# A change to a kernel

A Trainium2 kernel in raw Bass. Each change is traced through the code before it is run; then its result is given, and at the end why.

## The inputs

The reference program's inputs, by name, type and shape:

~~~text
L0_attn_x: float32 [1, 2048, 128]
L0_attn_W_in: float32 [2564, 128]
L0_attn_dw_weight: float32 [256, 4]
L0_attn_dw_bias: float32 [256]
L0_attn_W_out: float32 [128, 256]
L0_attn_skip: float32 [256]
L0_attn_dt_bias: float32 [4]
L0_attn_theta_raw: float32 [4, 128]
L0_attn_k_raw: float32 [4, 128]
L0_ffn_router_w: float32 [128, 8]
L0_ffn_router_b: float32 [8]
L0_ffn_sw1: float32 [128, 256]
L0_ffn_sb1: float32 [256]
L0_ffn_sw2: float32 [256, 128]
L0_ffn_sb2: float32 [128]
L0_ffn_rw1: float32 [8, 128, 256]
L0_ffn_rb1: float32 [8, 256]
L0_ffn_rw2: float32 [8, 256, 128]
L0_ffn_rb2: float32 [8, 128]
~~~

## The kernel

This version passes the check below. Parts that the changes do not touch are left out, as marked.

~~~python
from contextlib import ExitStack
import concourse.bass as bass
from concourse import mybir
F32 = mybir.dt.float32
ALU = mybir.AluOpType
ACT = mybir.ActivationFunctionType
AX = mybir.AxisListType
T, DM = 2048, 128
NH, HD, NS = 4, 64, 128
DI = NH * HD
TAPS = 4
NE, NX, HF = 8, 9, 256
TS = 128
GT = 4
NT, NG = T // TS, T // (TS * GT)
KP = GT * NH
GC = GT * TS
# ... lines 18 to 32 left out
UNITS = tuple((g, 0, GT) for g in range(NG - 1)) + ((NG - 1, 0, GT // 2), (NG - 1, GT // 2, GT))
EARLY, LAST = NG - 1, NG
# ... lines 35 to 43 left out
A_STATS, A_XN, A_XNT, A_ROUTER, A_WEIGHTS, A_ADDS = KP - 2, KP - 1, KP, KP + 1, KP + 3, KP + 4
# ... lines 45 to 49 left out
(F_STATS, F_XN, F_XNT, F_LOGITS, F_EXP, F_LOG1P, F_ROWS, F_BCAST, F_LOG, F_SCAN, F_CENTRE) = (
# ... lines 51 to 58 left out
def build(nc, x, w_inT, dw_wT, dw_bT, w_outT, skipT_in, dt_bias, theta_rawT, k_rawT,
          router_w, router_b, sw1, sb1T, sw2, sb2, rw1, rb1T, rw2, rb2, out):
    ctx = ExitStack()
    with ctx:
        def sb(name, *shape, dtype=F32):
            return ctx.enter_context(nc.sbuf_tensor(name, list(shape), dtype))
        def sem(name):
            return ctx.enter_context(nc.semaphore(name))
        winT = sb("winT", DM, 2 * DI + NH + 4 * NH * NS)
        taps = sb("taps", DM, TAPS, DI)
        biasu = sb("biasu", 128, 2)
        woT = sb("woT", 128, 2, DM)
        skipT = sb("skipT", 128, 2)
        dtbb = sb("dtbb", 128, NH)
        theta = sb("theta", NS, NH)
        avec = sb("avec", NS, NH)
        kvec = sb("kvec", NS, NH)
        sgt = sb("sgt", NS, 4 * NH)
        rw = sb("rw", DM, NE)
        rb = sb("rb", 128, NE)
        w1 = sb("w1", DM, NX, HF)
        b1 = sb("b1", 128, NX, 2)
        w2 = sb("w2", 128, NX, 2, DM)
        b2 = sb("b2", NX, DM)
        ident = sb("ident", 128, 128)
        before = sb("before", 128, NE, NE)
        causal = sb("causal", TS, TS)
        ones = sb("ones", 128, 1)
        keep = sb("keep", NS, KP * MID)
        eps_l2 = sb("eps_l2", 128, 1)
        mhalf = sb("mhalf", 128, 8)
        xr = [sb(f"xr{i}", 128, GT, DM) for i in range(3)]
        xn = sb("xn", 128, GT, DM)
        xnTs = [sb(f"xnT{i}", DM, HALO + GC) for i in range(2)]
# ... lines 93 to 98 stand in the diff
        ab = sb("ab", NS, 2 * PC)
        DTN = 1
        szT = sb("szT", 128, 2, GC)
        uT = sb("uT", 128, 2, GC)
        us = sb("us", 128, GT, DI)
        pr = sb("pr", NS, 4 * PC)
        hist = sb("hist", NS, RING * ST)
        start = sb("start", NS, ST)
        tp = sb("tp", NS, 2 * ST)
        tf = [sb(f"tf{i}", 128, GT * NE * NE) for i in range(2)]
        dtr = tf[1][0:KP, 0:TS]
        lraw, lx, le, lp0, lp1 = (tf[0][:, i * KP:(i + 1) * KP] for i in range(5))
        lp = [lp0, lp1]
        sqs = sb("sqs", NS, 2 * 4 * TS)
        squares = lambda t, i: t[:, i * 4 * TS:(i + 1) * 4 * TS].rearrange("p (j t) -> p j t", j=4)
        sq = [squares(sqs, 0), squares(sqs, 1), squares(hist, 0), squares(hist, 1), squares(hist, 2)]
        NSQ = len(sq)
        mm = [sb(f"mm{i}", NS, 4, 2, TS) for i in range(2)]
        big = sb("big", 128, 16 * 2 * TS)
        part = lambda i: big[:, i * 2 * TS:(i + 1) * 2 * TS].rearrange("p (i t) -> p i t", i=2)
        wt = [part(i) for i in range(8)]
        vt = [sb(f"vt{i}", NS, 2, TS) for i in range(2)]
        vts = [part(8 + i) for i in range(8)]
        gtm = sb("gtm", TS, 8 * TS)
        gts = [gtm[:, i * TS:(i + 1) * TS] for i in range(8)]
        rrow = sb("rrow", 128, 2, TS)
        nsq = sb("nsq", 128, 2, NH)
        rinv = sb("rinv", 128, 2, NH)
# ... lines 127 to 140 left out
        xnT2 = sb("xnT2", DM, GC)
# ... lines 142 to 159 left out
        RR = bank("RR")
# ... lines 161 to 167 left out
        ln_var, ln_rstd, ln_xn = sem("ln_var"), sem("ln_rstd"), sem("ln_xn")
        h_ready, h_free = sem("h_ready"), sem("h_free")
# ... lines 170 to 181 left out
        r_done, tail_done, rts_done, rt_done, z_done, y1_done, op_done, x2_done, xi_done = (sem(s) for s in
            ("r_done", "tail_done", "rts_done", "rt_done", "z_done", "y1_done", "op_done", "x2_done",
# ... lines 184 to 187 left out
        def coef2(f, kind, second):
            slot = MID + 1 + second if f else MID - second
            return view(ab, kind * PC + slot, (SL, KP), (2 if f else -2, DS))
        c1 = lambda f, second: coef2(f, 1 - f, second)
# ... lines 192 to 197 left out
        def fill_part(fill_op, scratch, i0, n, part):
            row = lambda f, comp, out: view(pr, comp * 2 * PC + (MID + 2 * i0 + out if f else MID - 2 * i0 - out),
                                            (SL, 2 * KP), (2 if f else -2, n))
            coef = lambda f, kind: view(ab, kind * PC + (MID + 1 + 2 * i0 if f else MID - 2 * i0),
# ... lines 202 to 206 left out
            if what == 1:
                fill_op(row(f, f, 1), row(f, f, 0), tmp(f), ALU.subtract)
# ... lines 209 to 216 left out
        LN1, LN2 = 0, 1
        def ln_index(kind, g):
            if kind == LN1:
                return max(2 * g - 1, 0)
            return 2 * g + 2 if g < NG - 1 else NG + g
        acc_before = lambda u, e: NX * (GT * UNITS[u][0] + UNITS[u][1]) + e * (UNITS[u][2] - UNITS[u][1])
        whole = lambda u: u < EARLY
        banks_of = lambda u: GV if u == EARLY else YY
        hh_of = lambda u, n: hh[n % 2] if whole(u) else hh_half[n % 2]
        USE = {}
        def plan(*name):
            USE[name] = len(USE)
        def plan_early(g, k):
            if k == F_XNT:
                plan("xnT", g)
# ... lines 232 to 242 left out
        for g in range(NG):
            for k in range(MID_STEPS):
# ... lines 245 to 255 left out
                else:
                    if k == A_XNT:
                        plan("xnT2", EARLY)
                    if k == A_ROUTER:
                        plan("router", EARLY)
                    if k >= A_ROUTER:
                        plan("hidden", EARLY, k - A_ROUTER)
            if g + 1 < NG:
                plan("u", g + 1, 1)
                plan("z", g + 1, 1)
                plan("xnT2", g)
# ... lines 267 to 273 left out
        for e in range(A_IN_LOOP, NE):
            plan("hidden", EARLY, e)
        plan("xnT2", LAST)
        plan("w9T", EARLY)
        plan("hidden", EARLY, NE)
        plan("router", LAST)
        for e in range(NX):
            if e == NE:
                plan("w9T", LAST)
            plan("hidden", LAST, e)
        h_read_of = lambda *name: USE[name] + 1
        @block.sync
        def _(sp):
            xv = x.rearrange("o (g c t) d -> (o g) t c d", g=NG, c=GT)
            ov = out.rearrange("o (g c t) d -> (o g) t c d", g=NG, c=GT)
            def dma_x(g):
                if g >= 3:
                    sp.wait_ge(st_out, 16 * (g - 2))
                sp.dma_start(xr[g % 3][:], xv[g]).then_inc(ld_x[g], 16)
# ... lines 293 to 316 left out
            for u, (g, c0, c1) in enumerate(UNITS):
                sp.wait_ge(acc, acc_before(u, NX))
                sp.dma_start(ov[g][:, c0:c1], xr[g % 3][:, c0:c1]).then_inc(st_out, 16)
                if g + 3 < NG:
                    dma_x(g + 3)
            sp.wait_ge(st_out, 16 * len(UNITS))
        LD_S, LD_U, LD_W, LD_F = 3 * 16, 2 * 16, 4 * 16, 11 * 16
        @block.tensor
        def _(pe):
            uses = [0]
            def h_bank(*name):
                n = USE[name]
# ... lines 329 to 333 left out
            def norm_T(kind, g):
                pe.wait_ge(ln_xn, ln_index(kind, g) + 1)
                hb = h_bank("xnT" if kind == LN1 else "xnT2", g)
                for c in range(*(UNITS[g][1:] if kind == LN2 else (0, GT))):
                    last = pe.transpose(hb[:, c * TS:(c + 1) * TS], xn[:, c, :], ident[:])
                last.then_inc(h_ready, 1)
            def front_early(g, k):
                if k == F_XNT:
                    norm_T(LN1, g)
                if k == F_LOGITS:
                    pe.wait_ge(h_free, h_read_of("xnT", g))
                    hb = h_bank("logits", g)
                    for c in range(GT):
                        last = pe.matmul(hb[:, NH * c:NH * c + NH],
                                         xnTs[g % 2][:, HALO + c * TS:HALO + (c + 1) * TS],
                                         winT[:, COL_DT:COL_DT + NH], start=True, stop=True)
                    last.then_inc(h_ready, 1)
                if k == F_ROWS:
                    pe.wait_ge(dt_done, g + 1)
                    hb = h_bank("rows", g)
                    pe.transpose(hb[0:KP, 0:TS], dtts[g % 2][:], ident[:]).then_inc(h_ready, 1)
                if 0 <= k - F_BCAST < NH:
                    h = k - F_BCAST
                    pe.wait_ge(h_free, h_read_of("rows", g))
                    hb = h_bank("bcast", g, h)
                    for c in range(GT):
                        row = NH * c + h
                        last = pe.matmul(hb[:, c * TS:(c + 1) * TS], ident[0:KP, row:row + 1].broadcast_to([KP, 128]),
                                         dtr, start=True, stop=True)
                    last.then_inc(h_ready, 1)
            def front_late(g, what, i):
# ... lines 365 to 385 left out
                last.then_inc(h_ready, 1)
            def router(u):
                pe.wait_ge(h_free, h_read_of("xnT2", u))
                hb = h_bank("router", u)
                for c in range(*UNITS[u][1:]):
                    last = pe.matmul(hb[:, NE * c:NE * c + NE], xnT2[:, c * TS:(c + 1) * TS], rw[:],
                                     start=True, stop=True)
                last.then_inc(h_ready, 1)
            def router_T(u):
                pe.wait_ge(w9_done, u + 1)
                hb = h_bank("w9T", u)
                for c in range(*UNITS[u][1:]):
                    last = pe.transpose(hb[0:NX, c * TS:(c + 1) * TS], w9[:, c, :], ident[:])
                last.then_inc(h_ready, 1)
            def hidden(u, e):
                if whole(u):
                    for i in range(2):
                        hb = h_bank("hidden", u, e, i)
                        pe.matmul(hb[:], w1[:, e, i * 128:(i + 1) * 128], xnT2[:], start=True, stop=True)\
                            .then_inc(h_ready, 1)
                else:
                    hb = h_bank("hidden", u, e)
                    if e == 0:
                        pe.wait_ge(h_free, h_read_of("xnT2", u))
                    cols = slice(UNITS[u][1] * TS, UNITS[u][2] * TS)
                    for i in range(2):
                        last = pe.matmul(hb[:, i * 2 * TS:(i + 1) * 2 * TS], w1[:, e, i * 128:(i + 1) * 128],
                                         xnT2[:, cols], start=True, stop=True)
                    last.then_inc(h_ready, 1)
            def expert_out(u, e):
                pe.wait_ge(h_free, h_read_of("hidden", u, e, 1) if whole(u) else h_read_of("hidden", u, e))
                g, c0, c1 = UNITS[u]
                n = u * NX + e
                h = hh_of(u, n)
                if e >= 2:
                    pe.wait_ge(acc, acc_before(u, e - 1))
                elif u == EARLY:
                    pe.wait_ge(gm_done, NT * NH)
                    pe.wait_ge(vt_done, NT * NH)
                yb = banks_of(u)[n % 2]
                for c in range(c0, c1):
                    to = slice((c - c0) * TS, (c - c0 + 1) * TS)
                    for i in range(2):
                        last = pe.matmul(yb[:, to], h[:, i, to], w2[:, e, i, :],
                                         start=(i == 0), stop=(i == 1 and e != NE))
                    if e == NE:
                        last = pe.matmul(yb[:, to], w9T[:, c * TS:(c + 1) * TS], b2[:], start=False, stop=True)
                last.then_inc(y_ready, 1)
            def proj(q):
                g, k = divmod(q, KP)
                c, h = divmod(k, NH)
                if q >= 2:
                    pe.wait_ge(mul_done, q - 1)
                b = BC[q % 2]
                xt = xnTs[g % 2][:, HALO + c * TS:HALO + (c + 1) * TS]
                for j in range(4):
                    col = COL_BC + h * 4 * NS + (0, 2, 1, 3)[j] * NS
                    last = pe.matmul(b[:, j * TS:(j + 1) * TS], winT[:, col:col + NS], xt, start=True, stop=True)
                last.then_inc(bc_ready, 1)
            def sums(tile):
                q = NH * tile
                hb = h_bank("sums", tile)
                pe.wait_ge(sq_done, q + NH)
                for i in range(2):
# ... lines 450 to 452 left out
                last.then_inc(h_ready, 1)
# ... lines 454 to 464 left out
            def norms_back(tile):
# ... lines 466 to 469 left out
                last.then_inc(h_ready, 1)
            def norms_C(tile):
# ... lines 472 to 476 left out
                last.then_inc(h_ready, 1)
            def tail(tile):
                pe.wait_ge(ub_done, tile + 1)
                pe.wait_ge(vt_done, NH * (tile + 1))
                if tile:
                    pe.wait_ge(z_done, tile)
# ... lines 483 to 524 left out
            for k in range(MID_STEPS):
                front_early(0, k)
# ... lines 527 to 533 left out
            for g in range(NG):
                for k in range(MID_STEPS):
# ... lines 536 to 553 left out
                    if g + 1 < NG:
                        front_early(g + 1, k)
# ... lines 556 to 558 left out
                    else:
                        if k == A_XNT:
                            norm_T(LN2, EARLY)
                        if k == A_ROUTER:
                            router(EARLY)
                        if k >= A_ROUTER:
                            hidden(EARLY, k - A_ROUTER)
                        if k > A_ROUTER:
                            expert_out(EARLY, k - A_ROUTER - 1)
                if g + 1 < NG:
                    front_late(g + 1, "u", 1)
                    front_late(g + 1, "z", 1)
                    norm_T(LN2, g)
# ... lines 572 to 575 left out
                            router_T(g)
                        hidden(g, e)
                        if e:
                            expert_out(g, e - 1)
                    expert_out(g, NE)
            for e in range(A_IN_LOOP, NE):
                hidden(EARLY, e)
                expert_out(EARLY, e - 1)
            norm_T(LN2, LAST)
            router_T(EARLY)
            hidden(EARLY, NE)
            expert_out(EARLY, NE - 1)
            router(LAST)
            hidden(LAST, 0)
            expert_out(EARLY, NE)
            for e in range(1, NX):
                if e == NE:
                    router_T(LAST)
                hidden(LAST, e)
                expert_out(LAST, e - 1)
            expert_out(LAST, NE)
        @block.scalar
        def _(act):
            uses = [0]
            def h_read(*name):
                n = USE[name]
                assert n == uses[0]
                uses[0] += 1
# ... lines 604 to 609 stand in the diff
                    xt = xnTs[g % 2]
                    if g:
                        act.wait_ge(h_free, h_read_of("xnT", g - 1))
                        act.activation(xt[:, 0:HALO], xnTs[(g - 1) % 2][:, GC:GC + HALO], ACT.Copy)
                    act.activation(xt[:, HALO:HALO + GC], hb[:], ACT.Copy).then_inc(h_free, 1)
                if k == F_LOGITS:
                    hb = h_read("logits", g)
                    act.activation(lraw, hb[:, 0:KP], ACT.Copy).then_inc(h_free, 1)
                if k == F_EXP:
                    act.wait_ge(dt_e, g + 1)
                    act.activation(le, lx, ACT.Exp).then_inc(dt_exp, 1)
                if k == F_ROWS:
                    hb = h_read("rows", g)
                    act.activation(dtr, hb[0:KP, 0:TS], ACT.Copy).then_inc(h_free, 1)
                if 0 <= k - F_BCAST < NH:
                    h = k - F_BCAST
                    hb = h_read("bcast", g, h)
                    if h == 0 and g:
                        act.wait_ge(de_done, g)
                        act.wait_ge(fill, FILL_OPS * g)
                    act.activation(den_of(h), hb[:].rearrange("p (c f t) -> p c f t", c=GT, f=2), ACT.Identity,
                                   bias=kvec[:, h:h + 1], scale=avec[:, h:h + 1])
                    act.activation(view(ab, DTN + h * SL, (NH * SL, GT), (1, TS)), by_tile(hb[:]), ACT.Copy)\
                        .then_inc(h_free, 1)
                if k == F_LOG:
                    act.wait_ge(den_done, NH * (g + 1))
                    act.activation(lden[:], lden[:], ACT.Ln, bias=1.0).then_inc(ln_den, 1)
            def inverse_den(g):
# ... lines 638 to 640 left out
                act.activation(powers(PC), logs, ACT.Exp, scale=-1.0).then_inc(inv_den, 1)
            def running_den(g):
                act.activation(powers(0), logs, ACT.Exp).then_inc(de_done, 1)
            def front_late(g, what, i):
# ... lines 645 to 648 left out
                if what == "u":
                    if g:
                        act.wait_ge(op_done, before)
                    for j in range(2):
                        last = act.activation(uT[:, j, tiles], by_half(hb)[:, j, :], ACT.Silu, bias=biasu[:, j:j + 1])
# ... lines 654 to 673 left out
            def pair(q):
# ... lines 675 to 678 left out
                if q >= NSQ:
                    act.wait_ge(h_ready, h_read_of("sums", (q - NSQ) // NH))
# ... lines 681 to 695 left out
            def norms_copy(tile):
# ... lines 697 to 699 left out
                act.activation(nsq[:], view(hb, 0, (TS, 2), (32, NH)), ACT.Identity, bias=eps_l2[:]).then_inc(h_free, 1)
# ... lines 701 to 712 left out
            def norm2(u):
                hb = h_read("xnT2", u)
                g, c0, c1 = UNITS[u]
                if 0 < u < LAST:
                    act.wait_ge(y_ready, NX * u)
                act.activation(xnT2[:, c0 * TS:c1 * TS], hb[:, c0 * TS:c1 * TS], ACT.Copy).then_inc(h_free, 1)
            def router_read(u):
                hb = h_read("router", u)
                g, c0, c1 = UNITS[u]
                act.activation(lg[:, c0:c1], hb[:, c0 * NE:c1 * NE].rearrange("p (c e) -> p c e", e=NE), ACT.Copy)\
                    .then_inc(h_free, 1)
            def router_exp(u):
                g, c0, c1 = UNITS[u]
                act.wait_ge(lg_c, u + 1)
                act.activation(el[:, c0:c1], ls[:, c0:c1], ACT.Exp).then_inc(el_done, 1)
            def router_T(u):
                hb = h_read("w9T", u)
                cols = slice(UNITS[u][1] * TS, UNITS[u][2] * TS)
                act.activation(w9T[:, cols], hb[0:NX, cols], ACT.Copy).then_inc(h_free, 1)
            def gelus(u, e):
                n = u * NX + e
                h = hh_of(u, n)
                hb = h_read("hidden", u, e, 0) if whole(u) else h_read("hidden", u, e)
                if n >= 2:
                    act.wait_ge(y_ready, n - 1)
                if whole(u):
                    act.activation(h[:, 0, :], hb[:], ACT.Gelu, bias=b1[:, e, 0:1]).then_inc(h_free, 1)
                    hb = h_read("hidden", u, e, 1)
                    act.activation(h[:, 1, :], hb[:], ACT.Gelu, bias=b1[:, e, 1:2]).then_inc(h_free, 1)
                else:
                    for i in range(2):
                        last = act.activation(h[:, i, :], hb[:, i * 2 * TS:(i + 1) * 2 * TS], ACT.Gelu,
                                              bias=b1[:, e, i:i + 1])
# ... lines 746 to 751 stand in the diff
                front_early(0, k)
            inverse_den(0)
            running_den(0)
            act.wait_ge(ld_w, LD_W)
            for i in range(2):
                for what in ("u", "z", "us"):
                    front_late(0, what, i)
            for n in range(CHUNKS):
                convert(0, n)
            for g in range(NG):
                for k in range(MID_STEPS):
                    if k < KP:
                        pair(KP * g + k)
                    if 0 <= k - COPIES < KP:
                        vt_copy(KP * g + k - COPIES)
                    for tile in due(g, k - 1, NORMS):
                        norms_copy(tile)
                    for tile in due(g, k - 1, NORMS_C):
                        norms_C_copy(tile)
                    for tile in due(g, k - 1, SUMS):
                        sums_copy(tile)
# ... lines 773 to 783 stand in the diff
                            router_read(EARLY)
                            router_exp(EARLY)
                        if k - 1 >= A_ROUTER:
                            gelus(EARLY, k - 1 - A_ROUTER)
                    if g + 1 < NG:
                        if k == F_INV:
                            inverse_den(g + 1)
                        if k == F_DEN:
                            running_den(g + 1)
# ... lines 793 to 798 stand in the diff
                    for e in range(NX):
                        if e == NE:
                            router_T(g)
                        gelus(g, e)
                        if e == 0:
                            router_exp(g)
                        for n, last in CONV_AFTER:
                            if e == last:
# ... lines 807 to 812 stand in the diff
            router_read(LAST)
            for e in range(NX):
                if e == NE:
                    router_T(LAST)
                gelus(LAST, e)
                if e == 0:
                    router_exp(LAST)
        @block.vector
        def _(dve):
            chain = [0]
            def link(ins):
                chain[0] += 1
                ins.then_inc(dve_chain, 1)
                dve.wait_ge(dve_chain, chain[0])
            def norm_stats(kind, u):
                g, c0, c1 = UNITS[u] if kind == LN2 else (u, 0, GT)
                xg = xr[g % 3]
                if kind == LN1:
                    dve.wait_ge(ld_x[g], 16)
# ... lines 832 to 861 stand in the diff
                                           lraw.rearrange("p (c h) -> p c h", c=GT),
                                           view(dtbb, 0, (0, GT), (1, NH)), ALU.add))
                    dve.tensor_scalar(lx, lx, 0.0, None, ALU.min).then_inc(dt_e, 1)
                if k == F_LOG1P:
                    dve.wait_ge(dt_exp, g + 1)
                    link(dve.tensor_scalar(le, le, E_MAX, None, ALU.min))
                    link(dve.tensor_scalar(lp[0], le, 1.0 / 9, None, ALU.mult))
                    for i, m in enumerate(range(8, 0, -1)):
                        c = (1.0 if m % 2 else -1.0) / m
                        link(dve.scalar_tensor_tensor(out=lp[(i + 1) % 2], in0=lp[i % 2], scalar=c, in1=le,
                                                      op0=ALU.add, op1=ALU.mult))
                    if g >= 2:
                        dve.wait_ge(ub_done, GT * (g - 1))
                    dve.tensor_scalar(dtts[g % 2][:], lp[0], DT_MIN, DT_MAX, ALU.max, ALU.min).then_inc(dt_done, 1)
                if 1 <= k - F_BCAST < 1 + NH:
                    h = k - F_BCAST - 1
                    dve.wait_ge(h_free, h_read_of("bcast", g, h))
                    dve.tensor_tensor(den_of(h), den_of(h), view(ab, DTN + h * SL, (NH * SL, GT), (MID, 2), (1, MID)),
                                      ALU.mult).then_inc(den_done, 1)
                if 0 <= k - F_SCAN < F_CENTRE - F_SCAN:
                    dve.wait_ge(ln_den, g + 1)
                    f = k - F_SCAN
                    run = view(lden, KP * MID if f else KP * MID - 1, (1 if f else -1, KP * MID))
                    dve.tensor_tensor_scan(run, keep[:], run, 0.0, ALU.mult, ALU.add if f else ALU.subtract)\
                        .then_inc(lcum, 1)
            def beta(g):
                dve.wait_ge(inv_den, g + 1)
# ... lines 889 to 914 left out
            def matrices(g, part):
                def after(n):
                    dve.wait_ge(mat_d, MAT_OPS * g + n)
                if part == 0:
                    dve.wait_ge(ab_done, g + 1)
                    if g:
                        dve.wait_ge(wv_done, KP * g)
                        dve.wait_ge(h_ready, h_read_of("sums", GT * g - 1))
                    for f in range(2):
                        dve.tensor_tensor(scr(f, 0), c1(f, 0), c2(f, 0), ALU.mult).then_inc(mat_d, 1)
                    dve.tensor_tensor(scr_x(1), c1(1, 1), c2(1, 0), ALU.mult).then_inc(mat_d, 1)
                if part == 1:
# ... lines 927 to 931 left out
                    for f in range(2):
                        after(4 + f)
                        dve.tensor_tensor(scr(f, 0), c1(f, 1), scr(f, 1), ALU.mult).then_inc(mat_d, 1)
                    after(6)
                    dve.tensor_tensor(scr_x(1), c2(1, 1), entry(1, "x", "x"), ALU.mult).then_inc(mat_d, 1)
                if part == 2:
                    for f in range(2):
                        after(7 + f)
                        dve.scalar_tensor_tensor(out=entry(f, "x", "v"), in0=scr(f, 0), scalar=-1.0, in1=c1(f, 0),
                                                 op0=ALU.mult, op1=ALU.subtract).then_inc(mat_d, 1)
# ... lines 942 to 997 left out
            def state_sum(tile):
# ... lines 999 to 1001 left out
                dve.tensor_tensor(zz[:], xi[tile % 2][:], RR[:].rearrange("p (i d) -> p i d", i=2), ALU.add)\
                    .then_inc(z_done, 1)
            def state(tile):
                k = NH * (tile % GT)
                dve.wait_ge(tr_done, tile // GT + 1)
                dve.wait_ge(z_done, tile)
# ... lines 1008 to 1021 left out
            def residual(tile):
                dve.wait_ge(op_done, tile + 1)
                xg = xr[(tile // GT) % 3][:, tile % GT, :]
                dve.tensor_tensor(xg, OO[:, 2 * TS:2 * TS + DM], xg, ALU.add).then_inc(x2_done, 1)
                g, c = divmod(tile, GT)
                if c and (g, c) != UNITS[LAST][:2]:
                    dve.wait_ge(x2_done, tile)
                    dve.bn_stats(stats[:, c - 1, :], xr[(tile // GT) % 3][:, c - 1, :])
            def router_max(u):
                g, c0, c1 = UNITS[u]
                at, n = slice(c0, c1), c1 - c0
                dve.wait_ge(h_free, h_read_of("router", u))
                link(dve.tensor_tensor(lg[:, at], lg[:, at], view(rb, 0, (0, n), (1, NE)), ALU.add))
                link(dve.tensor_reduce(lm[:, at], lg[:, at], AX.X, ALU.max))
                dve.tensor_tensor(ls[:, at], lg[:, at], view(lm, c0, (1, n), (0, NE)), ALU.subtract).then_inc(lg_c, 1)
            def router_stage(u, stage):
                g, c0, c1 = UNITS[u]
                at, n = slice(c0, c1), c1 - c0
                if stage:
                    dve.wait_ge(router_d, (ROUTER_STAGES - 1) * u + stage)
                lj = view(lg, c0 * NE, (NE, n), (0, NE), (1, NE))
                li = view(lg, c0 * NE, (NE, n), (1, NE), (0, NE))
# ... lines 1044 to 1062 left out
                if stage == 7:
                    if 0 < u < LAST:
                        dve.wait_ge(acc, acc_before(u, 0))
                    dve.memset(w9[:, at, NE:NX], 1.0)
                    dve.tensor_tensor(w9[:, at, 0:NE], selw[:, at], view(einv, c0, (1, n), (0, NE)), ALU.mult)\
                        .then_inc(w9_done, 1)
            def add_expert(u, e, c):
                g, c0, c1 = UNITS[u]
                n = u * NX + e
                if c == c0:
                    dve.wait_ge(y_ready, n + 1)
                if e == 0 and c == c0:
                    dve.wait_ge(w9_done, u + 1)
                yb = banks_of(u)[n % 2]
                if e:
                    dve.wait_ge(acc, acc_before(u, e - 1) + c - c0 + 1)
                xg = xr[g % 3][:, c, :]
                dve.scalar_tensor_tensor(out=xg, in0=yb[:, (c - c0) * TS:(c - c0 + 1) * TS], scalar=w9[:, c, e:e + 1],
                                         in1=xg, op0=ALU.mult, op1=ALU.add).then_inc(acc, 1)
            def add_half(u, e):
                for c in range(*UNITS[u][1:]):
                    add_expert(u, e, c)
            def between(g, slot):
                if g and slot < ROUTER_STAGES:
                    router_stage(g - 1, slot)
                if slot == SKIP_SLOT:
                    skip_gate(g)
                e, c = divmod(slot - EXPERT_SLOT, EXPERT_SLOTS)
                if g and 0 <= e < NX and c < GT:
                    add_expert(g - 1, e, c)
                n, late = divmod(slot - FILL_SLOT, EXPERT_SLOTS)
                if 0 <= n < 4 and late < 2:
                    if n == 0 and late == 0:
                        dve.wait_ge(conv, CHUNKS * g + FILLS[0][1] // CHUNK)
                    fill_part(fill_op, mm, *FILLS[0], 2 * n + late)
            dve.memset(ones[:], 1.0)
            dve.memset(mhalf[:], -0.5)
            dve.memset(eps_l2[:], EPS_L2)
            dve.memset(xnTs[0][:, 0:HALO], 0.0)
            identity_states()
            dve.memset(view(de, MID, (SL, 2 * KP), (1, 1)), 1.0)
            dve.memset(keep[:], 1.0).then_inc(cst, 1)
            dve.wait_ge(cst, 1)
            dve.memset(view(keep, 0, (MID, KP), (1, 1)), 0.0).then_inc(cst, 1)
            dve.wait_ge(cst, 2)
            front_early(0, F_STATS)
            dve.wait_ge(prep_a, 1)
            link(dve.tensor_scalar(sgt[:, 2 * NH:], sgt[:, 2 * NH:], 1.0, None, ALU.add))
            link(dve.reciprocal(sgt[:, 2 * NH:], sgt[:, 2 * NH:]))
            dve.tensor_scalar(kvec[:], sgt[:, 3 * NH:], K_MAX, None, ALU.mult)
# ... lines 1113 to 1119 stand in the diff
            last.then_inc(taps_done, 1)
            for k in range(F_XNT, MID_STEPS):
                front_early(0, k)
            beta(0)
            alpha(0)
            for part in range(3):
                matrices(0, part)
            for g in range(NG):
                for i in range(DS):
                    step_products(i)
                    between(g, 2 * i)
                    step_sums(g, i)
                    between(g, 2 * i + 1)
                for i0, n in FILLS[1:]:
                    dve.wait_ge(conv, CHUNKS * g + (i0 + n) // CHUNK)
                    for part in range(8):
                        fill_part(fill_op, mm, i0, n, part)
                dve.wait_ge(fill, FILL_OPS * (g + 1))
                for k in range(MID_STEPS):
                    for tile in due(g, k, STATE_SUM):
                        if tile % GT < GT - 1:
                            state_sum(tile)
                    if k < KP:
                        pair(KP * g + k)
                    for tile in due(g, k, OUT):
                        residual(tile)
                    for tile in due(g, k, TILE_OUT):
                        tile_out(tile)
                    if k < KP:
                        products(KP * g + k)
                    if 0 <= k - MASK < KP:
                        causal_g(KP * g + k - MASK)
                    for tile in due(g, k, STATE):
                        if tile:
                            state(tile)
                    if g + 1 < NG:
                        front_early(g + 1, k)
                        if k == F_BETA:
                            beta(g + 1)
                        if k == F_ALPHA:
                            alpha(g + 1)
                    else:
# ... lines 1162 to 1169 stand in the diff
                            for stage in range(ROUTER_STAGES):
                                router_stage(EARLY, stage)
                        if k == B_STATS:
                            dve.wait_ge(x2_done, NT)
                            norm_stats(LN2, LAST)
                        if k >= A_ADDS:
                            add_half(EARLY, k - A_ADDS)
                if g + 1 < NG:
                    dve.wait_ge(x2_done, GT * (g + 1))
# ... lines 1179 to 1189 stand in the diff
            for stage in range(4):
                router_stage(LAST, stage)
            for e in range(NE - 1, NX):
                add_half(EARLY, e)
            for stage in range(4, ROUTER_STAGES):
                router_stage(LAST, stage)
            for e in range(NX):
                add_half(LAST, e)
        @block.gpsimd
        def _(pool):
            chain = [0]
            def link(ins):
                chain[0] += 1
                ins.then_inc(pool_chain, 1)
                pool.wait_ge(pool_chain, chain[0])
            def rstd_of(n, c0=0, c1=GT):
# ... lines 1206 to 1212 stand in the diff
                if g:
                    link(pool.tensor_copy(edge[:, :, 0:NH], edge[:, :, KP:KP + NH]))
                pool.tensor_copy(edge[:, 0:2, NH:], view(p, TS, (SL, 2), (2 * SL, KP)))
                link(pool.tensor_tensor(edge[:, 2:4, NH:], view(p, W0 + TS, (SL, 2), (2 * SL, KP)),
                                        view(d, PC + TS, (0, 2), (SL, KP)), ALU.mult))
                link(pool.tensor_tensor(ew[:], edge[:, 2:4, 0:KP], view(d, 0, (0, 2), (SL, KP)), ALU.mult))
                first = lambda o: view(p, o, (0, 2), (2 * SL, KP))
                y = edge[:, 0:2, 0:KP]
                pool.tensor_tensor(tra[:, 0], first(W0 + SL), y, ALU.mult)
                pool.tensor_tensor(tra[:, 1], first(SL), ew[:], ALU.mult)
                pool.tensor_tensor(tra[:, 2], first(0), ew[:], ALU.mult)
                link(pool.tensor_tensor(tra[:, 3], first(W0), y, ALU.mult))
                pool.tensor_tensor(tr[:, :, 0, :], tra[:, 0], tra[:, 1], ALU.subtract)
                pool.tensor_tensor(tr[:, :, 1, :], tra[:, 2], tra[:, 3], ALU.subtract).then_inc(tr_done, 1)
            def wv(q):
                pool.wait_ge(mul_done, q + 1)
                if q >= 8:
                    pool.wait_ge(tail_done, (q - 8) // NH + 1)
                m = mm[q % 2]
                pool.tensor_tensor(wt[q % 8][:], m[:, 0], m[:, 3], ALU.add)
                if q >= 2:
                    pool.wait_ge(gv_done, q - 1)
                pool.tensor_tensor(vt[q % 2][:], view(m, 5 * TS, (-3 * TS, 2), (1, TS)),
                                   view(m, 3 * TS, (TS, 2), (1, TS)), ALU.subtract).then_inc(wv_done, 1)
            def matrices(g):
                pool.wait_ge(ab_done, g + 1)
                if g:
                    pool.wait_ge(h_ready, h_read_of("sums", GT * g - 1))
                link(pool.tensor_tensor(scr_x(0), c1(0, 1), c2(0, 0), ALU.mult))
                link(pool.tensor_scalar(entry(0, "x", "x"), scr_x(0), -1.0, 1.0, ALU.mult, ALU.add))
                link(pool.tensor_tensor(scr_x(0), c2(0, 1), entry(0, "x", "x"), ALU.mult))
                pool.tensor_tensor(entry(0, "v", "x"), c2(0, 0), scr_x(0), ALU.add).then_inc(mat_p, 1)
            def ubar(tile):
                g, c = divmod(tile, GT)
                pool.wait_ge(h_free, h_read_of("norms", tile))
                pool.tensor_tensor(rinv[:].rearrange("p i h -> p (i h)"), nsq[:].rearrange("p i h -> p (i h)"),
                                   mhalf[:], ALU.pow).then_inc(inv_done, 1)
                pool.wait_ge(inv_done, tile + 1)
                link(pool.tensor_tensor(du[:], rinv[:, 0, :], dtts[g % 2][:, NH * c:NH * c + NH], ALU.mult))
# ... lines 1252 to 1267 left out
            link(pool.memset(before[:], 1.0))
# ... lines 1269 to 1272 left out
            link(pool.affine_select(out=before[:], in_=before[:], compare_op=ALU.is_gt, fill=0.0, base=0,
# ... lines 1274 to 1278 left out
            for g in range(NG):
                for k in range(MID_STEPS):
# ... lines 1281 to 1286 left out
                    if g == NG - 1 and k == A_XN:
                        rstd_of(ln_index(LN2, EARLY), *UNITS[EARLY][1:])
                    if k < KP:
                        wv(KP * g + k)
                    if g + 1 < NG and k == F_STATS:
                        rstd_of(ln_index(LN1, g + 1))
                if g + 1 < NG:
                    matrices(g + 1)
                    rstd_of(ln_index(LN2, g))
            rstd_of(ln_index(LN2, LAST), *UNITS[LAST][1:])
def kernel(**inputs):
# ... lines 1298 to 1313 left out
    for name, v in laid.items():
        v = np.ascontiguousarray(v)
        arrays[f"in_{name}"] = v
        args[name] = nc.dram_tensor(f"in_{name}", v.shape, mybir.dt.from_np(v.dtype), kind="ExternalInput").ap()
    args["out"] = nc.dram_tensor("out_0", (1, T, DM), F32, kind="ExternalOutput").ap()
# ... lines 1319 to 1321 left out
~~~

## The check

Each version is built for the chip and then run in the instruction-level simulator with its race detector on. The run must end, and the outputs must be finite and agree with the reference within bounds. A version can fail by a data race, a semaphore race, a deadlock, NaN or inf, wrong values, a read of memory that it has not written, or a refusal by the build. The simulator fills memory that was never written with NaN and refuses most reads of bytes that still belong to an earlier tile.

## Change 1, to the kernel above

~~~diff
--- before.py
+++ after.py
@@ -93,6 +93,8 @@
         stats = sb("stats", 128, GT, 6)
         mv = sb("mv", 128, GT, 2)
         rstd = sb("rstd", 128, GT)
+        shift = sb("shift", 128, GT)
+        nmean = sb("nmean", 128, GT)
         dtts = [sb(f"dtt{i}", 128, KP) for i in range(2)]
         lden = sb("lden", NS, 2 * KP * MID)
         de = sb("de", NS, 2 * PC)
@@ -604,6 +606,20 @@
                 act.wait_ge(h_ready, n + 1)
                 return HB[n % 2]
             by_tile = lambda t: t.rearrange("p (c t) -> p c t", c=GT)
+            def norm_apply(kind, u):
+                g, c0, c1 = UNITS[u] if kind == LN2 else (u, 0, GT)
+                n = ln_index(kind, u)
+                act.wait_ge(ln_rstd, n + 1)
+                if kind == LN2:
+                    last = ("xnT", u + 1) if whole(u) else ("xnT2", u - 1)
+                else:
+                    last = ("xnT2", g - 2) if g >= 2 else ("xnT", g - 1)
+                if n:
+                    act.wait_ge(h_ready, USE[last] + 1)
+                for c in range(c0, c1):
+                    last = act.activation(xn[:, c, :], xr[g % 3][:, c, :], ACT.Identity, bias=shift[:, c:c + 1],
+                                          scale=rstd[:, c:c + 1])
+                last.then_inc(ln_xn, 1)
             def front_early(g, k):
                 if k == F_XNT:
                     hb = h_read("xnT", g)
@@ -746,6 +762,7 @@
                     last.then_inc(h_free, 1)
             act.wait_ge(ld_s, LD_S)
             act.activation(sgt[:, 2 * NH:4 * NH], sgt[:, 0:2 * NH], ACT.Exp, scale=-1.0).then_inc(prep_a, 1)
+            norm_apply(LN1, 0)
             act.wait_ge(cst_g, 1)
             act.wait_ge(prep, 1)
             for k in range(MID_STEPS):
@@ -773,11 +790,15 @@
                     for tile in due(g, k - 1, TAIL):
                         rts_copy(tile)
                     if g + 1 < NG:
+                        if k == F_XN:
+                            norm_apply(LN1, g + 1)
                         front_early(g + 1, k - 1)
                         for what, at in (("u", L_U), ("z", L_Z), ("us", L_US)):
                             if k - 1 == at:
                                 front_late(g + 1, what, 0)
                     else:
+                        if k == A_XN:
+                            norm_apply(LN2, EARLY)
                         if k - 1 == A_XNT:
                             norm2(EARLY)
                         if k - 1 == A_ROUTER:
@@ -793,6 +814,7 @@
                 if g + 1 < NG:
                     front_late(g + 1, "u", 1)
                     front_late(g + 1, "z", 1)
+                    norm_apply(LN2, g)
                     norm2(g)
                     router_read(g)
                     front_late(g + 1, "us", 1)
@@ -807,6 +829,7 @@
                                 convert(g + 1, n)
             for e in range(A_IN_LOOP - 1, NE):
                 gelus(EARLY, e)
+            norm_apply(LN2, LAST)
             norm2(LAST)
             router_T(EARLY)
             gelus(EARLY, NE)
@@ -832,30 +855,16 @@
                 for c in range(GT) if kind == LN1 else (c1 - 1,):
                     last = dve.bn_stats(stats[:, c, :], xg[:, c, :])
                 link(last)
+                if ln_index(kind, u):
+                    dve.wait_ge(ln_rstd, ln_index(kind, u))
                 for c in range(c0, c1):
                     last = dve.bn_aggr(mv[:, c, :], stats[:, c, :])
                 link(last)
+                dve.tensor_scalar(nmean[:, c0:c1], mv[:, c0:c1, 0], -1.0, None, ALU.mult)
                 dve.tensor_scalar(mv[:, c0:c1, 1], mv[:, c0:c1, 1], EPS_LN, None, ALU.add).then_inc(ln_var, 1)
-            def norm_apply(kind, u):
-                g, c0, c1 = UNITS[u] if kind == LN2 else (u, 0, GT)
-                xg = xr[g % 3]
-                n = ln_index(kind, u)
-                dve.wait_ge(ln_rstd, n + 1)
-                if kind == LN2:
-                    last = ("xnT", u + 1) if whole(u) else ("xnT2", u - 1)
-                else:
-                    last = ("xnT2", g - 2) if g >= 2 else ("xnT", g - 1)
-                if n:
-                    dve.wait_ge(h_ready, USE[last] + 1)
-                for c in range(c0, c1):
-                    last = dve.tensor_scalar(xn[:, c, :], xg[:, c, :], mv[:, c, 0:1], rstd[:, c:c + 1],
-                                             ALU.subtract, ALU.mult)
-                last.then_inc(ln_xn, 1)
             def front_early(g, k):
                 if k == F_STATS:
                     norm_stats(LN1, g)
-                if k == F_XN:
-                    norm_apply(LN1, g)
                 if k == F_EXP:
                     dve.wait_ge(h_free, h_read_of("logits", g))
                     link(dve.tensor_tensor(lx.rearrange("p (c h) -> p c h", c=GT),
@@ -1113,7 +1122,6 @@
             link(dve.tensor_scalar(theta[:], sgt[:, 2 * NH:3 * NH], PI, None, ALU.mult))
             dve.tensor_tensor(avec[:], theta[:], theta[:], ALU.mult).then_inc(prep, 1)
             dve.wait_ge(prep, 1)
-            front_early(0, F_XN)
             dve.wait_ge(ld_u, LD_U)
             for k in range(TAPS):
                 last = dve.tensor_tensor(taps[:, k, :], taps[:, k, :], winT[:, COL_U:COL_U + DI], ALU.mult)
@@ -1162,8 +1170,6 @@
                         if k == A_STATS:
                             dve.wait_ge(x2_done, GT * g + GT // 2)
                             norm_stats(LN2, EARLY)
-                        if k == A_XN:
-                            norm_apply(LN2, EARLY)
                         if k == A_ROUTER + 1:
                             router_max(EARLY)
                         if k == A_WEIGHTS:
@@ -1179,11 +1185,9 @@
                     norm_stats(LN2, g)
                     state_sum(GT * (g + 1) - 1)
                     matrices(g + 1, 0)
-                    norm_apply(LN2, g)
                     matrices(g + 1, 1)
                     router_max(g)
                     matrices(g + 1, 2)
-            norm_apply(LN2, LAST)
             for e in range(MID_STEPS - A_ADDS, NE - 1):
                 add_half(EARLY, e)
             router_max(LAST)
@@ -1206,7 +1210,8 @@
                 pool.wait_ge(ln_var, n + 1)
                 if n:
                     pool.wait_ge(ln_xn, n)
-                pool.tensor_tensor(rstd[:, c0:c1], mv[:, c0:c1, 1], mhalf[:, c0:c1], ALU.pow).then_inc(ln_rstd, 1)
+                link(pool.tensor_tensor(rstd[:, c0:c1], mv[:, c0:c1, 1], mhalf[:, c0:c1], ALU.pow))
+                pool.tensor_tensor(shift[:, c0:c1], nmean[:, c0:c1], rstd[:, c0:c1], ALU.mult).then_inc(ln_rstd, 1)
             def crossings(g):
                 p, d = pr, de
                 W0 = 2 * PC
~~~

### Trace

1. Hunks in order.
 - SBUF: new `shift` and `nmean`, each [128, 4] fp32, 16 bytes per partition.
 - Scalar block: new `norm_apply`, reads `xr`, `shift`, `rstd`; writes `xn`; waits `ln_rstd`, `h_ready`; increments `ln_xn`.
 - Scalar calls: LN1 of group 0 after `prep_a`; LN1 of g+1 at `k == F_XN`; LN2 EARLY at `k == A_XN`; LN2 of g before `norm2(g)`; LN2 LAST before `norm2(LAST)`.
 - Vector: `norm_stats` gains a wait on `ln_rstd` and the write of `nmean`; `norm_apply` and its five calls go.
 - GpSimd: `pow` is linked, then `shift = nmean * rstd` carries the `ln_rstd` increment.

2. Indices. T=2048 and TS*GT=512 give NG=4, EARLY=3, LAST=4. `ln_index` gives LN1: 0, 1, 3, 5 for g=0..3, and LN2: 2, 4, 6, 7, 8 for u=0..4. The vector stream calls `norm_stats` as LN1 0, LN1 1, LN2 0, LN1 2, LN2 1, LN1 3, LN2 2, EARLY, LAST, which is 0..8 without gap. The scalar calls and the printed `rstd_of` calls follow that order. The `rstd_of` for index 0 is in left-out setup lines; the old vector apply needed it too.

3. Arithmetic. Old: (x - mean) * rstd. New: Identity of rstd*x + shift, with shift = (-1*mean)*rstd. `nmean` reads `mv[..., 0]`; the in-place EPS add touches only `mv[..., 1]`. Both follow `link(last)` on `bn_aggr`. The values agree up to fp32 rounding.

4. Operands. The activation takes [128,1] `bias` and `scale` from SBUF and a [128,128] tile in and out of SBUF. The Trainium skill's ScalarE page allows per-partition pointer operands for both. `den_of` already uses Identity with both forms. GpSimd multiplies [128, n] SBUF slices, with no PSUM involved. Shapes match: `nmean[:, c0:c1]` against `mv[:, c0:c1, 0]`, both [128, 4] or [128, 2]. The growth of 32 bytes per partition is small.

5. Could `shift` read `rstd` before `pow` lands? GpSimd program order does not by itself provide that, but the new `link(...)` increments `pool_chain` and waits for it, so `pow` has completed. `ln_rstd` rises on `shift`, after both writes. Closed.

6. Does GpSimd see `nmean` complete? `ln_var` is on the next vector instruction, which has its own output. The vector queue is strict FIFO, and both instructions are elementwise over the same short slice. The skill warns that a same-engine read needs a semaphore, but this reader waits on a later instruction's completion. The kernel relies on the same shape elsewhere: `memset(w9[:, at, NE:NX])` followed by a `w9_done` increment on the next instruction. The page does not state completion order for the vector engine explicitly, so a small doubt stays.

7. Reuse of `mv` and `nmean`. Index n overwrites them in `bn_aggr` and the new scale. The new `dve.wait_ge(ln_rstd, n)` requires `rstd_of(n-1)` to be finished, which is the last reader of both. For n=1 it needs 1, for n=4 it needs 4, for n=8 it needs 8. The first call has no reader before it. Closed.

8. Reuse of `rstd` and `shift`. `rstd_of(n)` waits `ln_xn >= n`, now raised by scalar's last activation of index n-1. Both its operands are read by those activations. Closed.

9. `xn`. For n=1 the scalar waits `USE[("xnT", 0)] + 1` on `h_ready`; for LN1 g=2 (n=3) `("xnT2", 0)`; for LN2 u=1 (n=4) `("xnT", 2)`; for LAST `("xnT2", 3)`. Each is the tensor engine's transpose of index n-1. EARLY is not `whole`, so it names `("xnT2", 2)`, index 6, again n-1. The transposes wait `ln_xn >= n+1`. Closed.

10. `xr`, which scalar now reads and vector writes. For the read: `norm_stats` follows `ld_x[g]` or `x2_done`, then `ln_var`, then `ln_rstd`, so scalar sees final values. For the later write: could `add_expert` overwrite `xr` while scalar still reads it? It waits `y_ready`; `expert_out` waits on hidden reads, which follow `xnT2`, which follows `norm_T` and `ln_xn`. For LN1 the next writer is `residual` behind `op_done`, from work that follows the transposes. EARLY reads chunks 0 and 1 while later residuals write 2 and 3; LAST reads 2 and 3 while EARLY's adds write 0 and 1. The refill DMA waits `acc`. Closed.

11. Waits lost by vector. Its old wait on `ln_rstd` before `matrices(g+1, 1)` also implied GpSimd's `matrices(g+1)`, issued before `rstd_of`. Does part 1 or 2 now read early? Lines 927 to 931 are left out. In the first group `for part in range(3): matrices(0, part)` runs after `alpha(0)` with no apply between, and GpSimd needs `ab_done` for its share, so a separate wait must serve that group. The old `h_ready` wait guarded `xn` only, which vector no longer touches.

12. Start-up deadlock. Vector waits `prep_a` after `norm_stats(LN1, 0)`; scalar raises `prep_a` before blocking on `ln_rstd >= 1`. Scalar's first transposed read needs `ln_xn` anyway, so nothing it owed earlier is withheld by the move. The old order needed the same GpSimd step before any `xnT`. Closed.

13. In-loop LN1. Scalar blocks at `F_XN` after its pair, copies and tail reads of that step. It needs vector and GpSimd only through `F_STATS`. The tensor engine blocks at `F_XNT`, having issued earlier steps. The constants are left out, but the order of names fits.

14. Group end. Tensor: `front_late` u, z, then `norm_T`. Scalar: u, z, then apply, `norm2`. GpSimd: `matrices(g+1)` then `rstd_of`, needing `ab_done` from work finished in the loop. Vector reaches `norm_stats` on its own `x2_done`. No cycle shows.

15. EARLY. Vector produces stats at k=14 and waits `ln_rstd >= 7`, met by LN2 of group 2. GpSimd computes at k=15 before its `wv(63)`. Scalar blocks at k=15 after `pair(63)` and the `k - 1` copies; tensor transposes at k=16. A cycle would close if GpSimd's left-out lines at k=15 waited for scalar work of step 16. Printed `norms_copy` lies before the apply in scalar's step, but `ubar`'s slot is not printed, so this remains only a possible risk.

16. LAST. Scalar finishes `gelus(EARLY, 7)`, whose wait `y_ready >= 33` is met by `expert_out(EARLY, 5)`, issued before `hidden(EARLY, 7)`. It then applies and the tensor engine transposes next. Vector's `add_half` calls to e=7-1 do not depend on the apply, so `acc` keeps rising. `router_max(LAST)` comes after them and waits for `router(LAST)`, which in the tensor stream waits on EARLY adds already done. Closed.

17. Weighing. No printed line yields a certain fault. The riskiest new access is scalar's read of `xr` against vector's in-place adds, closed by `dve.wait_ge(y_ready, n + 1)` through the `ln_xn` chain. The remaining doubts are unprinted slots at k=15 and waits in `matrices`. The forecast is a pass.

Verdict before the run: it passes the check (chance of passing: 85 in 100).

### Result

The version failed with a data race.

~~~text
PsumBankConflict: PSUM bank conflict (core 0): PE WRITE(RR) and the earlier DVE READ(RR) both use PSUM bank 4, partitions 0-31, and nothing orders them: the earlier instruction is DVE instruction #293 and engine PE is only synchronized with DVE instructions through #292.
Prior Instruction I-4350 : DVE TensorTensor wait:S[xi_done]>=4 out=[dt.float32@zz_set:[[512, 128], [1, 512]]] in=[dt.float32@xi1_set:[[512, 128], [1, 512]], dt.float32@RR_set:[[512, 128], [1, 512]]] op=AluOpType.add  update:S[z_done]++1
Current Instruction I-678 :  PE Matmult wait:S[h_free]>=42 out=[dt.float32@RR_set:[[512, 128], [1, 128]]] in=[dt.float32@w2_set:[[2304, 128], [1, 128]], dt.float32@gtm_set:[[1024, 128], [1, 128]]] start_tensor_calc=True stop_tensor_calc=False tile_size=(128, 128) tile_position=(0, 0) 
~~~

## Trying a fix

The message pairs the tensor engine's `h_free >= 42` matmul, I-678, which reads `w2` and writes `RR`, with vector instruction #293. That earlier read is I-4350, the add in `state_sum` that waits `xi_done >= 4` and raises `z_done`: likely tile 3, at the end of group 0. Only `expert_out` reads `w2`, so `RR` is likely one of `YY`; for `e < 2` in a whole unit it waits only for hidden reads. Formerly vector ran `norm_stats`, `state_sum`, `matrices(g+1, 0)`, `norm_apply`, so `ln_xn` in `norm_T` covered #293. Moving that call to scalar leaves `ln_var`, `ln_rstd`, `ln_xn`, which start before `state_sum`, likely at #292. The repair needs an edge from the sum to the first bank writes. `z_done`, which `tail` already uses, supplies it; a wait in `norm_T` would delay unrelated work. `EARLY` has its own bank waits, and `tail(15)` waits `z_done` for 15 before `LAST`.

~~~diff
--- before.py
+++ after.py
@@ -425,4 +425,6 @@
                     pe.wait_ge(gm_done, NT * NH)
                     pe.wait_ge(vt_done, NT * NH)
+                elif whole(u):
+                    pe.wait_ge(z_done, GT * (u + 1))
                 yb = banks_of(u)[n % 2]
                 for c in range(c0, c1):
~~~

After `state_sum(GT * (g + 1) - 1)` the count is 4, 8 or 12, exactly `GT * (u + 1)`, so both first experts follow the read of `RR`. No cycle is added: the tensor engine formerly waited for that sum even earlier, through `ln_xn`, and the sum needs no expert output. No space is added. The risk is a second order that vector's old apply supplied, hidden in left-out lines, above all around `EARLY` and the buffers shared with `gtm`. A pass is more likely. Chance of passing: 80 in 100.

The patched version passed the check.

The pass confirms that the wait on `z_done` orders the matmul behind the sum; the patched version was not run on a chip. The patch cures the fault and keeps the whole change. It gives up any overlap of a unit's first expert output with the group's last `state_sum`, also where that output goes to the other `YY` bank. That `RR` is one of `YY` was marked likely, since those lines are left out; the message and the pass bear it out, because the matmul that reads `w2` writes `RR` and the wait in `expert_out` for whole units removes the report. The printed code shows no other place to mend.

## Why change 1 failed

The deciding rule is in the message and the Trainium skill's PSUM page: two engines on one bank and quadrant must be ordered. Before the change, the DVE increment of `ln_xn` supplied that order. On a chip an overlap raises `PSUM_COLLISION` with wrong reads, and an early write would replace what `state_sum` has yet to read from `RR`. How often the timing allows it was not measured.

The trace in hindsight. Step 11 went wrong. It listed "Waits lost by vector" and closed with "The old `h_ready` wait guarded `xn` only", but never asked what the lost DVE increment of `ln_xn` had ordered for the waiting engine. Step 9 closed on `ln_xn >= n+1` for `xn` alone, and step 14 looked only for a cycle. Step 17 then named scalar's read of `xr` as the riskiest new access and kept doubts only about the slots at k=15 and the waits in `matrices`; the fault was none of these but the lost order on `RR`.

The aliasing was within reach: HB, BC and GV, each indexed by `% 2`, with `OO` and `RR` make eight banks if none of these is shared (the lines that assign them, `RR` apart, are left out), so `YY` would have to share with them, and `RR` was a candidate to test.

The deadlock doubt of step 15 did not come about: the patched version keeps that order and ended its run. The counts in steps 2, 7 and 16 stand.

To carry over. When an instruction that raises a semaphore moves to another engine, list every earlier instruction of the old engine that the semaphore's waiters were ordered behind, above all its last PSUM reads, and for each one that conflicts with what a waiter does next, check that another wait still orders the two, or add one.
